# A change to a kernel

A Trainium2 kernel in raw Bass. Each change is traced through the code before it is run; then its result is given, and at the end why.

## The inputs

From the reference program:

~~~python
kernel_name = 'mk_flamingo_gated_d1_seqx_r2_12b81b'
~~~

The reference program's inputs, by name, type and shape:

~~~text
x: float32 [16, 512, 512]
ctx_2048: float32 [16, 512, 1024]
itok_Bx1_68_817: int32 [16, 1]
g_xattn: float32 [1]
g_ffn: float32 [1]
L0_xattn_b: float32 [512]
L0_ffn_w1: float32 [8, 512, 256]
L0_ffn_b1: float32 [8, 256]
L0_ffn_w2: float32 [8, 256, 512]
L0_ffn_b2: float32 [8, 512]
L0_ffn_centroids: float32 [8, 512]
L0_ffn_w_route: float32 [8, 512]
~~~

## The kernel

This version passes the check below. Parts that the changes do not touch are left out, as marked.

~~~python
from contextlib import ExitStack
import concourse.bass as bass
from concourse import mybir
F32 = mybir.dt.float32
F32R = mybir.dt.float32r
I32 = mybir.dt.int32
ALU = mybir.AluOpType
ACT = mybir.ActivationFunctionType
AX = mybir.AxisListType
P = 128
HG = 4
STEPS_IN_BODY = 8
LN_EPS = 1e-5
NORM_EPS = 1e-12
MASK = -1e12
ROUND = float(3 << 22)
RSQRT_BITS = float(0x5F3759DF)
FAR = float(1 << 20)
class Step:
    def __init__(self, rnd, l, groups):
        self.rnd, self.l, self.groups = rnd, l, groups
    def on(self, off):
        return self.rnd is not None or 0 <= self.l + off < self.groups
    def count(self, per, off, k):
        v = per * (self.l + off) + k
        return v if self.rnd is None else self.rnd * (per * STEPS_IN_BODY) + v
    def batch(self, per, off, k):
        v = per * ((self.l + off) // 4) + k
        return v if self.rnd is None else self.rnd * (per * STEPS_IN_BODY // 4) + v
    def pair(self, per, off, k):
        v = per * ((self.l + off) // 2) + k
        return v if self.rnd is None else self.rnd * (per * STEPS_IN_BODY // 2) + v
    def bpair(self, per, off, k):
        v = per * ((self.l + off) // 8) + k
        return v if self.rnd is None else self.rnd * (per * STEPS_IN_BODY // 8) + v
    def g(self, off=0):
        return (self.l + off) % 4
TURNS = [("T0", 3), ("XT", -5), ("T1", 3), ("MT", 1), ("T2", 3), ("RK", -6), ("T3", 3), ("OT", -1),
         ("T4", 3), ("LG", -5), ("T5", 3), ("T6", 3), ("T7", 3)]
FIRST, LAST = -8, 7
RSQRT_STEPS = 13
def rsqrt(dve, y, t, v, done, at):
    dve.tensor_scalar(y.bitcast(I32), v.bitcast(I32), -0.5, RSQRT_BITS, ALU.mult, ALU.add).then_inc(done, 1)
    for n in range(3):
        dve.wait_ge(done, at(4 * n + 1))
        dve.tensor_tensor(t, y, y, ALU.mult).then_inc(done, 1)
        dve.wait_ge(done, at(4 * n + 2))
        dve.tensor_tensor(t, t, v, ALU.mult).then_inc(done, 1)
        dve.wait_ge(done, at(4 * n + 3))
        dve.tensor_scalar(t, t, -0.5, 1.5, ALU.mult, ALU.add).then_inc(done, 1)
        dve.wait_ge(done, at(4 * n + 4))
        dve.tensor_tensor(y, y, t, ALU.mult).then_inc(done, 1)
    dve.wait_ge(done, at(RSQRT_STEPS))
def turn_table(groups):
    table, k = {}, 0
    for n in range(FIRST, groups + LAST):
        for name, off in TURNS:
            if 0 <= n + off < groups:
                table[(n, name)] = k
                k += 1
    return table
def flamingo_kernel(nc, x, ctx_in, lens, g_xattn, g_ffn, b_in, w1, b1, w2, b2, cent, w_route, out):
    B, S, D = x.shape
    E, _, DE = w1.shape
    H = 16
    DH = D // H
    NG = H // HG
    NT = S // P
    G = B * NG
    TOK = B * S
    KD = D // P
    KE = DE // P
    CAP = TOK
    BLK = 512
    LIST = E * CAP
    assert NG == 4 and NT == 4 and S == 512 and D == 512 and B % 2 == 0 and E == 8 and DH == 32
    W3 = 3 * DH
    LN2 = RSQRT_STEPS + 6
    LN1 = RSQRT_STEPS + 10
    turns = turn_table(G)
    per_round = len(TURNS) * STEPS_IN_BODY
    x_d = x.rearrange("b (i p) d -> b p i d", p=P)
    c_d = ctx_in.rearrange("b (i p) d -> b p i d", p=P)
    out_d = out.rearrange("b (i p) d -> b p i d", p=P)
    out_rows = out.rearrange("b s d -> (b s) d")
    xn_d = nc.dram_tensor("xn_rows", (TOK, D), F32).ap()
    bm_d = nc.dram_tensor("bias_mask_rows", (B, 2, S), F32).ap()
    list_d = nc.dram_tensor("expert_lists", (LIST + BLK, 2), I32).ap()
    tab_d = nc.dram_tensor("block_table", (P, 2), I32).ap()
    outer = ExitStack()
    with outer:
        def keep(name, shape, dt=F32):
            return outer.enter_context(nc.sbuf_tensor(name, shape, dt))
        def sem(name):
            return outer.enter_context(nc.semaphore(name))
        ident = keep("ident", [P, P])
        ones = keep("ones", [P, P])
        lower = keep("lower", [P, P])
        msum = keep("msum", [P, E])
        tab = keep("tab", [1, 2 * P + 2], I32)
        hold = keep("hold", [P, 9])
        with ExitStack() as ctx:
            def sb(name, shape, dt=F32):
                return ctx.enter_context(nc.sbuf_tensor(name, shape, dt))
            def ps(name, shape):
                return ctx.enter_context(nc.psum_tensor(name, shape, F32))
            stA = sb("stA", [P, 4, HG, S], F32R)
            stB = sb("stB", [P, 4, HG, S], F32R)
            rowQ = sb("rowQ", [P, 2, NT, HG, W3], F32R)
            rowK = sb("rowK", [P, 2, NT, HG, W3], F32R)
            xin = sb("xin", [P, 2, NT, D])
            kin = sb("kin", [P, 2, NT, D])
            vin = sb("vin", [P, 2, NT, D])
            xres = sb("xres", [P, 2, NT, D])
            prob = sb("prob", [P, 2, HG, S])
            xg = sb("xg", [P, 2, NT, P])
            attT = sb("attT", [P, 2, S])
            rden = sb("rden", [P, S])
            xn2 = sb("xn2", [P, 2, D])
            xT = sb("xT", [P, KD, P])
            st6 = sb("st6", [P, NT, 6])
            mv = sb("mv", [P, NT, 2])
            mean = sb("mean", [P, 2, NT])
            varx = sb("varx", [P, NT])
            varx2 = sb("varx2", [P, NT])
            rstd = sb("rstd", [P, 2, NT])
            mx = sb("mx", [P, NT, HG])
            nm = sb("nm", [P, NT, 2, HG], F32R)
            mT = sb("mT", [2 * HG, S], F32R)
            tanh_a = sb("tanh_a", [P, 1])
            tanh_f = sb("tanh_f", [P, 1])
            live = sb("live", [P, B])
# ... lines 133 to 156 left out
            with (nc.sbuf_tensor("len_i", [P, B], I32) as len_i,
                  nc.sbuf_tensor("len_f", [P, B], F32) as len_f,
                  nc.sbuf_tensor("len_c", [B, 2], I32) as len_c,
                  nc.sbuf_tensor("len_cf", [B, 2], F32) as len_cf,
                  nc.sbuf_tensor("kpos", [B, S], I32) as kpos,
                  nc.sbuf_tensor("b_split", [B, 2, S], F32R) as b_split,
                  nc.sbuf_tensor("gates_in", [P, 2], F32) as gates_in,
                  nc.sbuf_tensor("cn", [E, 3], F32) as cn,
                  nc.sbuf_tensor("empty", [P, LIST // P, 2], I32) as empty):
# ... lines 166 to 177 left out
                with nc.Block() as block:
                    @block.sync
                    def _(sp):
                        sp.dma_start(len_i[:, :], lens.rearrange("b a -> a b").to_broadcast([P, B])).then_inc(s_load, 16)
                        sp.dma_start(len_c[:, 0:1], lens).then_inc(s_load, 16)
                        sp.dma_start(b_row, b_in.rearrange("(a s) -> a s", a=1).to_broadcast([B, S])).then_inc(s_load, 16)
                        sp.dma_start(gates_in[:, 0:1], g_xattn.rearrange("(a s) -> a s", a=1).to_broadcast([P, 1])).then_inc(s_load, 16)
                        sp.dma_start(gates_in[:, 1:2], g_ffn.rearrange("(a s) -> a s", a=1).to_broadcast([P, 1])).then_inc(s_load, 16)
                        sp.dma_start(cen, cent).then_inc(s_load, 16)
                        sp.dma_start(wro, w_route).then_inc(s_load, 16)
                        sp.wait_ge(s_pool, 8)
                        sp.dma_start(list_d[0:LIST, :].rearrange("(p c) t -> p c t", p=P), empty[:, :, :]).then_inc(s_put, 16)
                        sp.dma_start(list_d[LIST:LIST + BLK, :].rearrange("(p c) t -> p c t", p=P),
                                     empty[:, 0:BLK // P, :]).then_inc(s_put, 16)
                        sp.wait_ge(s_dve, 12)
                        sp.dma_start(bm_d, b_split[:, :, :].bitcast(F32)).then_inc(s_put, 16)
                        sp.wait_ge(s_put, 48)
                    @block.gpsimd
                    def _(pool):
                        pool.memset(ident[:, :], 0.0).then_inc(s_pool, 1)
                        pool.memset(lower[:, :], 0.0).then_inc(s_pool, 1)
                        pool.memset(ones[:, :], 1.0).then_inc(s_pool, 1)
                        pool.memset(msum[:, :], 0.0).then_inc(s_pool, 1)
                        pool.iota(kpos[:, :], pattern=[[1, S]], base=0, channel_multiplier=0).then_inc(s_pool, 1)
                        pool.iota(eo_i[:, :], pattern=[[CAP, E]], base=-int(FAR), channel_multiplier=0).then_inc(s_pool, 1)
                        pool.iota(tok_i[:, :], pattern=[[0, 1]], base=0, channel_multiplier=1).then_inc(s_pool, 1)
                        pool.memset(empty[:, :, :], int(FAR)).then_inc(s_pool, 1)
                        pool.wait_ge(s_pool, 8)
                        pool.affine_select(out=ident[:, :], in_=ident[:, :], compare_op=ALU.not_equal, fill=1.0,
                                           base=0, pattern=[[-1, P]], channel_multiplier=1).then_inc(s_pool, 1)
                        pool.affine_select(out=lower[:, :], in_=lower[:, :], compare_op=ALU.is_ge, fill=1.0,
                                           base=0, pattern=[[-1, P]], channel_multiplier=1).then_inc(s_pool, 1)
                    @block.vector
                    def _(dve):
                        dve.memset(stA[96:P, :, :, :].bitcast(F32), 1.0)
                        dve.memset(stB[96:P, :, :, :].bitcast(F32), 1.0)
                        dve.wait_ge(s_load, 16 * 7)
                        dve.wait_ge(s_pool, 7)
                        dve.tensor_copy(len_f[:, :], len_i[:, :]).then_inc(s_dve, 1)
                        dve.tensor_copy(len_cf[:, 0:1], len_c[:, 0:1]).then_inc(s_dve, 1)
                        dve.tensor_copy(kpos_f, kpos[:, :]).then_inc(s_dve, 1)
                        dve.wait_ge(s_dve, 3)
                        dve.tensor_scalar(live[:, :], len_f[:, :], 1.0, None, ALU.is_ge).then_inc(s_dve, 1)
                        dve.tensor_scalar(len_cf[:, 1:2], len_cf[:, 0:1], 1.0, None, ALU.is_ge).then_inc(s_dve, 1)
                        dve.tensor_scalar(b_all, kpos_f, len_cf[:, 0:1], MASK, ALU.is_ge, ALU.mult).then_inc(s_dve, 1)
                        dve.tensor_tensor_reduce(cen2, cen, cen, 1.0, 0.0, ALU.mult, ALU.add,
                                                 cn[:, 0:1]).then_inc(s_dve, 1)
                        dve.wait_ge(s_dve, 7)
                        dve.tensor_tensor(kpos_f, b_all, b_row, ALU.add).then_inc(s_dve, 1)
                        dve.tensor_scalar(cn[:, 1:2], cn[:, 0:1], NORM_EPS * NORM_EPS, None, ALU.max).then_inc(s_dve, 1)
                        dve.wait_ge(s_dve, 9)
                        dve.tensor_scalar(b_all, kpos_f, len_cf[:, 1:2], None, ALU.mult).then_inc(s_dve, 1)
                        dve.wait_ge(s_dve, 10)
                        dve.tensor_copy(b_split[:, 0, :], b_all).then_inc(s_dve, 1)
                        dve.wait_ge(s_dve, 11)
                        dve.tensor_tensor(b_split[:, 1, :], b_all, b_split[:, 0, :].bitcast(F32),
                                          ALU.subtract).then_inc(s_dve, 1)
                        dve.tensor_copy(e_off[:, :], eo_i[:, :]).then_inc(s_dve, 1)
                        dve.tensor_copy(token[:, :], tok_i[:, :]).then_inc(s_dve, 1)
                        rsqrt(dve, cn[:, 0:1], cn[:, 2:3], cn[:, 1:2], s_dve, lambda k: 14 + k)
                        dve.tensor_scalar(cen2, cen, cn[:, 0:1], None, ALU.mult).then_inc(s_dve, 1)
                        dve.wait_ge(s_pe, 1)
                        dve.tensor_copy(routeT[:, :, :], psT[0][:, 0:KD * 2 * E].rearrange("p (k e) -> p k e", k=KD)).then_inc(s_dve, 1)
                    @block.scalar
                    def _(act):
                        act.wait_ge(s_load, 16 * 7)
                        act.activation(tanh_a[:, :], gates_in[:, 0:1], ACT.Tanh).then_inc(s_act, 1)
                        act.activation(tanh_f[:, :], gates_in[:, 1:2], ACT.Tanh).then_inc(s_act, 1)
                    @block.tensor
                    def _(pe):
                        pe.wait_ge(s_load, 16 * 7)
                        pe.wait_ge(s_pool, 10)
                        pe.wait_ge(s_dve, 15 + RSQRT_STEPS)
                        for k in range(KD):
                            pe.transpose(psT[0][:, 2 * E * k:2 * E * k + E], cen2[:, k * P:(k + 1) * P], ident[0:E, 0:E])
                            last = pe.transpose(psT[0][:, 2 * E * k + E:2 * E * k + 2 * E], wro[:, k * P:(k + 1) * P],
                                                ident[0:E, 0:E])
                        last.then_inc(s_pe, 1)
# ... lines 256 to 282 left out
            def turn_of(st, name, off=0):
                if st.rnd is None:
                    k = turns[(st.l + off, name)]
                    return k % 2, k // 2
                k = turns[(STEPS_IN_BODY + st.l + off, name)]
                return k % 2, st.rnd * (per_round // 2) + (k // 2 - per_round // 2)
            def put_turn(eng, st, name):
                i, before = turn_of(st, name)
                eng.wait_ge(s_took[i], before)
                return psT[i], s_turn[i]
            def take_turn(eng, st, name):
                i, before = turn_of(st, name)
                eng.wait_ge(s_turn[i], before + 1)
                return psT[i], s_took[i]
            def all_steps(eng, step):
                for n in range(FIRST, 8):
                    step(Step(None, n, G))
                with eng.Fori(1, G // STEPS_IN_BODY - 1) as rnd:
                    for l in range(STEPS_IN_BODY):
                        step(Step(rnd, l, G))
                for n in range(G - STEPS_IN_BODY, G + LAST):
                    step(Step(None, n, G))
            block = ctx.enter_context(nc.Block())
            @block.sync
            def _(sp):
                def step(st):
                    if st.g() == 0:
                        par = (st.l // 4) % 2
                        if st.on(8):
                            if st.rnd is not None or st.l >= 0:
                                sp.wait_ge(s_lo, st.count(2, 4, 0))
                            b = st.batch(1, 8, 0)
                            sp.dma_start(xin[:, par, :, :], x_d[bass.ds(b, 1)].rearrange("a p i d -> p (a i) d")).then_inc(s_x[par], 16)
                            sp.dma_start(kin[:, par, :, :], c_d[bass.ds(b, 1), :, :, 0:D].rearrange("a p i d -> p (a i) d")).then_inc(s_k[par], 16)
                        if st.on(0):
                            if st.rnd is not None or st.l >= 8:
                                sp.wait_ge(s_x1[par], st.bpair(16, 0, 0))
                                sp.wait_ge(s_ln2, st.count(LN2, -4, 0))
                            b = st.batch(1, 0, 0)
                            sp.dma_start(xres[:, par, :, :], x_d[bass.ds(b, 1)].rearrange("a p i d -> p (a i) d")).then_inc(s_res[par], 16)
                    if st.g() == 1 and st.on(4):
                        par = (st.l // 4 + 1) % 2
                        if st.rnd is not None or st.l >= 4:
                            sp.wait_ge(s_pv, st.batch(16, 0, 0))
                        b = st.batch(1, 4, 0)
                        sp.dma_start(vin[:, par, :, :], c_d[bass.ds(b, 1), :, :, D:2 * D].rearrange("a p i d -> p (a i) d")).then_inc(s_v[par], 16)
                    if st.on(3):
                        g = st.g(3)
                        if st.rnd is not None or st.l >= 1:
                            sp.wait_ge(s_qk, st.count(16, 0, 0))
                        b = st.batch(1, 3, 0)
                        for j in range(HG):
                            sp.dma_start(stA[96:98, g, j, :].bitcast(F32), bm_d[bass.ds(b, 1)].rearrange("a t s -> (a t) s")).then_inc(s_bm[g], 16)
                    if st.on(1):
                        i, before = turn_of(st, "MT")
                        sp.wait_ge(s_took[i], before + 1)
                        for t in range(2):
                            sp.dma_start(stB[98 + t:99 + t, st.g(1), :, :].bitcast(F32), mT[HG * t:HG * t + HG, :].bitcast(F32)).then_inc(s_md[(st.l + 1) % 2], 16)
                    if st.g() == 1 and st.on(-5):
                        par = (st.l // 4 + 1) % 2
                        i, before = turn_of(st, "OT", -1)
                        sp.wait_ge(s_took[i], before + 1)
                        b = st.batch(1, -4, 0)
                        sp.dma_start(out_d[bass.ds(b, 1)].rearrange("a p i d -> p (a i) d"), xres[:, par, :, :]).then_inc(s_x1[par], 16)
                    if st.on(-4):
                        sp.wait_ge(s_ln2, st.count(LN2, -4, LN2))
                        t = st.count(1, -4, 0)
                        sp.dma_start(xn_d.rearrange("(t p) d -> t p d", p=P)[bass.ds(t, 1)].rearrange("a p d -> (a p) d"),
                                     xn2[:, st.l % 2, :]).then_inc(s_xns[st.l % 2], 16)
                all_steps(sp, step)
                for i in range(2):
                    sp.wait_ge(s_x1[i], 16 * (B // 2))
                    sp.wait_ge(s_xns[i], 16 * (G // 2))
            @block.gpsimd
            def _(pool):
                def step(st):
                    if st.on(4):
                        r = st.l % 2
                        q3 = rowQ[:, r, :, :, :].rearrange("p i h c -> p (i h) c")
                        k3 = rowK[:, r, :, :, :].rearrange("p i h c -> p (i h) c")
                        pool.wait_ge(s_xg, st.count(4, 4, 4))
                        pool.wait_ge(s_hi, st.count(2, 4, 1))
                        pool.tensor_tensor(q3[:, :, 2 * DH:W3], xg[:, r, :, :].rearrange("p i (h c) -> p (i h) c", c=DH),
                                           q3[:, :, 0:DH].bitcast(F32), ALU.subtract).then_inc(s_lo, 1)
                        kpar = ((st.l + 4) // 4) % 2
                        ksrc = kin[:, kpar, :, st.g() * P:(st.g() + 1) * P]
                        pool.wait_ge(s_hi, st.count(2, 4, 2))
                        pool.tensor_tensor(rowK[:, r, :, :, DH:2 * DH], ksrc.rearrange("p i (h c) -> p i h c", c=DH),
                                           rowK[:, r, :, :, 0:DH].bitcast(F32), ALU.subtract).then_inc(s_lo, 1)
                    if st.on(-6):
                        r = st.l % 2
                        pool.wait_ge(s_disp, st.count(7, -6, 7))
                        if st.rnd is not None:
                            pool.tensor_tensor(hold[:, 3 + r:4 + r], ones[:, 0:1], ones[:, 0:1], ALU.add)
                        for e in range(E):
                            pool.indirect_dma_start(list_d, bass.IndirectOffsetOnAxis(ap=slot[:, r, e:e + 1], axis=0),
                                                    entry[:, r, e, :], None, bounds_check=LIST - 1,
                                                    oob_is_err=False).then_inc(s_list[r], 16)
                all_steps(pool, step)
                for i in range(2):
                    pool.wait_ge(s_list[i], 16 * E * (G // 2))
            @block.scalar
            def _(act):
                def evac_stack(st, k):
                    side, j, g = k % 2, k // 2, st.g(3)
                    if k == 0:
                        if st.rnd is not None or st.l >= 1:
                            act.wait_ge(s_qk, st.count(16, 0, 0))
                    bank, took = take_turn(act, st, f"T{k}")
                    dst = (stB, stA)[side]
                    act.activation(dst[0:W3, g, j, :], bank[0:W3, :], ACT.Copy).then_inc(took, 1)
                def step(st):
                    for s in range(16):
                        u, j = s // 4, s % 4
                        if st.on(0):
                            if j == 0 and (u >= 2 or st.rnd is not None or st.l >= 1):
                                act.wait_ge(s_pv, st.count(4, 0, u - 1))
                            act.wait_ge(s_qk, st.count(16, 0, s + 1))
                            act.activation(prob[:, u % 2, j, :], psS[j % 2][:, :], ACT.Exp).then_inc(s_exp, 1)
                        if j % 2 == 0 and st.on(3):
                            evac_stack(st, 2 * u + j // 2)
                        if s == 1 and st.on(-5):
                            bank, took = take_turn(act, st, "XT")
                            act.activation(xT[:, :, :].rearrange("p k t -> p (k t)"), bank[:, :], ACT.Copy).then_inc(took, 1)
                        if s == 3 and st.on(1):
                            if st.rnd is not None or st.l >= 0:
                                act.wait_ge(s_md[st.l % 2], st.pair(32, 0, 32))
                            bank, took = take_turn(act, st, "MT")
                            act.activation(mT[:, :], bank[0:2 * HG, :], ACT.Copy).then_inc(took, 1)
                        if s == 15 and st.on(-5):
                            act.wait_ge(s_route, st.count(5, -5, 5))
                            act.activation(expo[:, (st.l + 1) % 2, :], shifted[:, (st.l + 1) % 2, :], ACT.Exp).then_inc(s_gexp, 1)
                all_steps(act, step)
            @block.tensor
            def _(pe):
# ... lines 418 to 434 left out
                def turn_rows(st, k):
                    side, j = k % 2, k // 2
                    r = (st.l + 3) % 2
                    if k == 0:
                        pe.wait_ge(s_hi, st.count(2, 3, 2))
                        pe.wait_ge(s_lo, st.count(2, 3, 2))
                    bank, done = put_turn(pe, st, f"T{k}")
                    src = (rowQ, rowK)[side]
                    for i in range(NT):
                        last = pe.transpose(bank[0:W3, i * P:(i + 1) * P], src[:, r, i, j, :].bitcast(F32), ident[:, :])
                    last.then_inc(done, 1)
                def step(st):
                    for s in range(16):
                        u, j = s // 4, s % 4
                        if st.on(0):
# ... lines 450 to 454 left out
                            pe.matmul(psS[j % 2][:, :], stA[0:100, g, j, kt * P:(kt + 1) * P], stB[0:100, g, j, :],
                                      start=True, stop=True).then_inc(s_qk, 1)
                        if st.on(2):
                            i, g = s // 4, st.g(2)
# ... lines 459 to 465 left out
                            pe.matmul(psM[s % 2][:, :], stB[0:98, g, j, i * P:(i + 1) * P], stA[0:98, g, j, :],
                                      start=True, stop=True).then_inc(s_m, 1)
                        if j == 1:
                            if u > 0 and st.on(0):
# ... lines 470 to 487 left out
                        if s == 5 and st.on(-6):
# ... lines 489 to 492 left out
                            pe.matmul(bank[:, 0:E], lower[:, :], mask[:, st.l % 2, :], start=True, stop=False)
                            pe.matmul(bank[:, 0:E], ones[:, :], msum[:, :], start=False, stop=True).then_inc(done, 1)
                        if s == 7 and st.on(-1):
                            pe.wait_ge(s_norm, st.count(2, -1, 2))
# ... lines 497 to 509 left out
            def _(dve):
                def ln2(st, part):
                    i, par = st.g(), ((st.l + 4) // 4) % 2
                    src = xres[:, par, i, :]
                    if part == 0:
# ... lines 515 to 521 left out
                        dve.wait_ge(s_ln2, st.count(LN2, -4, 2))
                        dve.tensor_scalar(varb[:, 0:1], mvb[:, 1:2], LN_EPS, None, ALU.add).then_inc(s_ln2, 1)
                        dve.tensor_copy(varb[:, 1:2], mvb[:, 1:2]).then_inc(s_ln2, 1)
                        dve.wait_ge(s_ln2, st.count(LN2, -4, 4))
                        rsqrt(dve, rsb[:, :], rst[:, :], varb[:, :], s_ln2, lambda k: st.count(LN2, -4, 4 + k))
                        dve.tensor_scalar(nrm[:, 1:2], mvb[:, 1:2], rsb[:, 1:2], float(D) ** 0.5, ALU.mult, ALU.mult).then_inc(s_ln2, 1)
                    else:
# ... lines 529 to 531 left out
                        dve.tensor_scalar(nrm[:, 0:1], nrm[:, 1:2], rsb[:, 0:1], NORM_EPS, ALU.mult, ALU.max)
                        dve.tensor_scalar(xn2[:, st.l % 2, :], src, mvb[:, 0:1], rsb[:, 0:1], ALU.subtract, ALU.mult).then_inc(s_ln2, 1)
                def route(st):
                    r = (st.l + 1) % 2
# ... lines 536 to 543 left out
                    dve.scalar_tensor_tensor(out=logit[:, :], in0=lg[:, 0:E], scalar=gsum[:, 1:2], in1=lg[:, E:2 * E],
                                             op0=ALU.mult, op1=ALU.add).then_inc(s_route, 1)
                    dve.wait_ge(s_route, c(2))
                    dve.memset(hold[:, 1:2], 0.0)
                    dve.max(top8[:, :], logit[:, :]).then_inc(s_route, 1)
                    dve.wait_ge(s_route, c(3))
                    dve.tensor_scalar(mask[:, r, :], logit[:, :], top8[:, 1:2], None, ALU.is_ge).then_inc(s_route, 1)
                    dve.tensor_scalar(shifted[:, r, :], logit[:, :], top8[:, 0:1], None, ALU.subtract).then_inc(s_route, 1)
                def dispatch(st):
                    r = st.l % 2
# ... lines 554 to 561 left out
                    bank, took = take_turn(dve, st, "RK")
                    dve.tensor_tensor(slot_f[:, :], bank[:, 0:E], e_off[:, :], ALU.add).then_inc(took, 1)
                    dve.wait_ge(s_disp, c(1))
                    dve.reciprocal(gsum[:, 0:1], gsum[:, 0:1]).then_inc(s_disp, 1)
                    b, before = turn_of(st, "RK")
                    dve.wait_ge(s_took[b], before + 1)
                    dve.tensor_tensor(slot_f[:, :], slot_f[:, :], mask[:, r, :], ALU.mult).then_inc(s_disp, 1)
                    dve.tensor_tensor(msum[:, :], msum[:, :], mask[:, r, :], ALU.add).then_inc(s_msum, 1)
                    dve.wait_ge(s_disp, c(2))
                    dve.tensor_scalar(entry[:, r, :, 1].bitcast(F32), chosen[:, :], gsum[:, 0:1], tanh_f[:, 0:1],
                                      ALU.mult, ALU.mult).then_inc(s_disp, 1)
                    dve.wait_ge(s_disp, c(3))
                    dve.tensor_scalar(slot[:, r, :], slot_f[:, :], FAR, None, ALU.add).then_inc(s_disp, 1)
                    dve.tensor_scalar(entry[:, r, :, 0], mask[:, r, :], 0.0, token[:, 0:1], ALU.mult, ALU.add).then_inc(s_disp, 1)
                    dve.wait_ge(s_disp, c(6))
                    dve.tensor_scalar(token[:, :], token[:, :], float(P), None, ALU.add).then_inc(s_disp, 1)
                def stats(st, i):
                    par = (st.l // 4) % 2
# ... lines 580 to 585 left out
                    if i == NT - 1:
                        dve.wait_ge(s_stat, st.batch(LN1, 8, 8))
                        dve.tensor_copy(mean[:, par, :], mv[:, :, 0])
                        dve.tensor_scalar(varx[:, :], mv[:, :, 1], LN_EPS, None, ALU.add).then_inc(s_stat, 1)
                        dve.wait_ge(s_stat, st.batch(LN1, 8, 9))
                        rsqrt(dve, rstd[:, par, :], varx2[:, :], varx[:, :], s_stat, lambda k: st.batch(LN1, 8, 9 + k))
                        dve.tensor_scalar(rstd[:, par, :], rstd[:, par, :], live[:, bass.ds(st.batch(1, 8, 0), 1)],
                                          float(DH) ** -0.5, ALU.mult, ALU.mult).then_inc(s_stat, 1)
                def rows(st, part):
                    r, g, par = st.l % 2, st.g(), ((st.l + 4) // 4) % 2
                    if part == 0:
# ... lines 597 to 599 left out
                        for i in range(NT):
                            dve.tensor_scalar(xg[:, r, i, :], xin[:, par, i, g * P:(g + 1) * P], mean[:, par, i:i + 1],
                                              rstd[:, par, i:i + 1], ALU.subtract, ALU.mult).then_inc(s_xg, 1)
                    if part == 1:
                        if st.rnd is not None or st.l + 4 >= 2:
# ... lines 605 to 617 left out
                def step(st):
                    for s in range(16):
# ... lines 620 to 641 left out
                        if s == 8 and st.on(-1):
# ... lines 643 to 647 left out
                            dve.scalar_tensor_tensor(out=dst, in0=bank[:, :].rearrange("p (i d) -> p i d", i=NT),
                                                     scalar=tanh_a[:, 0:1], in1=dst, op0=ALU.mult, op1=ALU.add).then_inc(took, 1)
                        if s == 9 and st.on(-5):
                            route(st)
# ... lines 652 to 657 left out
                    if st.on(2):
# ... lines 659 to 664 left out
                        dve.scalar_tensor_tensor(out=nm[:, :, 1, :], in0=mx[:, :, :], scalar=-1.0,
                                                 in1=nm[:, :, 0, :].bitcast(F32), op0=ALU.mult, op1=ALU.subtract).then_inc(s_nm, 1)
                all_steps(dve, step)
        with ExitStack() as ctx:
            def sb(name, shape, dt=F32):
                return ctx.enter_context(nc.sbuf_tensor(name, shape, dt))
            def ps(name, shape):
                return ctx.enter_context(nc.psum_tensor(name, shape, F32))
            NS = BLK // P
            w1s = sb("w1s", [P, 2, KD, DE])
            w2s = sb("w2s", [P, 2, KE, D])
            b1s = sb("b1s", [P, 2, KE])
            b2s = sb("b2s", [P, 2, D])
            ids = sb("ids", [P, 2, NS, 2], I32)
# ... lines 679 to 684 left out
            nblk = sb("nblk", [P, E])
            cum = sb("cum", [P, 2, E])
            qcol_i = sb("qcol_i", [P, 1], I32)
            qcol = sb("qcol", [P, 1])
            before = sb("before", [P, E])
            scr8 = sb("scr8", [P, E])
            place = sb("place", [P, 6])
            tab_i = sb("tab_i", [P, 2], I32)
            banks = [ps(f"bankb{i}", [P, 512]) for i in range(8)]
            psT, psH, psY = banks[0:2], banks[2:4], banks[4:8]
            t_pe = sem("table_counts")
            t_dve = sem("table_steps")
            t_pool = sem("table_iota")
            t_sp = sem("table_moved")
            with nc.Block() as block:
                @block.tensor
                def _(pe):
                    pe.matmul(psT[0][:, 0:E], ones[:, :], msum[:, :], start=True, stop=True).then_inc(t_pe, 1)
                @block.gpsimd
                def _(pool):
                    pool.iota(qcol_i[:, :], pattern=[[0, 1]], base=0, channel_multiplier=1).then_inc(t_pool, 1)
                @block.vector
                def _(dve):
                    done = 0
                    def then(ins):
                        nonlocal done
                        done += 1
                        ins.then_inc(t_dve, 1)
                        dve.wait_ge(t_dve, done)
                    dve.memset(rows[:, :, :, :], 0.0)
                    dve.wait_ge(t_pe, 1)
                    dve.wait_ge(t_pool, 1)
                    then(dve.tensor_copy(qcol[:, :], qcol_i[:, :]))
                    then(dve.tensor_scalar(cnt[:, :], psT[0][:, 0:E], (BLK - 1) / 2.0, 1.0 / BLK, ALU.add, ALU.mult))
                    then(dve.tensor_scalar(cnt[:, :], cnt[:, :], ROUND, None, ALU.add))
                    then(dve.tensor_scalar(nblk[:, :], cnt[:, :], ROUND, None, ALU.subtract))
                    then(dve.tensor_copy(cum[:, 0, :], nblk[:, :]))
                    src = 0
                    for k in (1, 2, 4):
                        then(dve.tensor_copy(cum[:, 1 - src, 0:k], cum[:, src, 0:k]))
                        then(dve.tensor_tensor(cum[:, 1 - src, k:E], cum[:, src, k:E], cum[:, src, 0:E - k], ALU.add))
                        src = 1 - src
                    then(dve.tensor_scalar(before[:, :], cum[:, src, :], qcol[:, 0:1], None, ALU.is_le))
                    then(dve.tensor_reduce(place[:, 0:1], before[:, :], AX.X, ALU.add))
                    then(dve.tensor_tensor_reduce(scr8[:, :], before[:, :], nblk[:, :], 1.0, 0.0, ALU.mult, ALU.add,
                                                  place[:, 1:2]))
                    then(dve.tensor_tensor(place[:, 2:3], qcol[:, :], place[:, 1:2], ALU.subtract))
                    then(dve.tensor_scalar(place[:, 2:3], place[:, 2:3], float(BLK), None, ALU.mult))
                    then(dve.tensor_scalar(place[:, 3:4], place[:, 0:1], float(CAP), place[:, 2:3], ALU.mult, ALU.add))
                    then(dve.tensor_scalar(tab_i[:, 0:1], place[:, 3:4], float(LIST), None, ALU.min))
                    then(dve.tensor_scalar(tab_i[:, 1:2], place[:, 0:1], float(E - 1), None, ALU.min))
                    then(dve.tensor_scalar(place[:, 4:5], cum[:, src, E - 1:E], 0.5, 0.25, ALU.mult, ALU.add))
                    then(dve.tensor_scalar(place[:, 5:6], place[:, 4:5], ROUND, None, ALU.add))
                    then(dve.tensor_scalar(tab[0:1, 2 * P:2 * P + 1], place[0:1, 5:6], ROUND, None, ALU.subtract))
                @block.sync
                def _(sp):
                    sp.wait_ge(t_dve, 19)
                    sp.dma_start(tab_d, tab_i[:, :]).then_inc(t_sp, 16)
                    sp.wait_ge(t_sp, 16)
                    sp.dma_start(tab[0:1, 0:2 * P], tab_d.rearrange("(a q) t -> a (q t)", a=1)).then_inc(t_sp, 16)
                    sp.wait_ge(t_sp, 32)
            f_ids = [sem(f"ids_loaded{i}") for i in range(2)]
            f_w = [sem(f"weights_loaded{i}") for i in range(2)]
            f_rows = [sem(f"rows_gathered{i}") for i in range(2)]
            f_add = [sem(f"rows_added{i}") for i in range(2)]
            f_hold = sem("pool_held")
            f_xt = sem("rows_turned")
            f_xs = sem("turned_taken")
            f_h = sem("hidden_ready")
            f_g = sem("gelu_done")
            f_y = sem("out_ready")
            f_s = sem("bias_added")
            f_o = sem("gate_applied")
            def rounds(eng):
                n = eng.value_load(tab[0:1, 2 * P:2 * P + 1], min_val=1, max_val=P // 2)
                return eng.Fori(0, n)
            with nc.Block() as block:
                @block.sync
                def _(sp):
                    with rounds(sp) as r:
                        for h in range(2):
                            sp.wait_ge(f_add[h], r * (16 * NS))
                            start = sp.value_load(tab[0:1, bass.ds(r * 4 + 2 * h, 1)], min_val=0, max_val=LIST)
                            expert = sp.value_load(tab[0:1, bass.ds(r * 4 + (2 * h + 1), 1)], min_val=0, max_val=E - 1)
                            sp.dma_start(ids[:, h, :, :], list_d[bass.ds(start, BLK), :].rearrange("(c p) t -> p c t", p=P)).then_inc(f_ids[h], 16)
                            sp.dma_start(w1s[:, h, :, :], w1[bass.ds(expert, 1)].rearrange("a (k p) n -> p (a k) n", p=P)).then_inc(f_w[h], 16)
                            sp.dma_start(b1s[:, h, :], b1[bass.ds(expert, 1)].rearrange("a (k p) -> p (a k)", p=P),
                                         allow_slow_non_contiguous=True).then_inc(f_w[h], 16)
                            sp.dma_start(w2s[:, h, :, :], w2[bass.ds(expert, 1)].rearrange("a (k p) n -> p (a k) n", p=P)).then_inc(f_w[h], 16)
                            sp.dma_start(b2s[:, h, :], b2[bass.ds(expert, 1), :].to_broadcast([P, D])).then_inc(f_w[h], 16)
                @block.gpsimd
                def _(pool):
                    with rounds(pool) as r:
                        for h in range(2):
                            pool.wait_ge(f_hold, r * 4 + h)
                            pool.wait_ge(f_ids[h], r * 16 + 16)
                            pool.wait_ge(f_xt, r * 8)
                            pool.tensor_tensor(hold[:, 5:6], ones[:, 0:1], ones[:, 0:1], ALU.add).then_inc(f_hold, 1)
                            for c in range(NS):
                                pool.indirect_dma_start(rows[:, h, c, :], None, xn_d,
                                                        bass.IndirectOffsetOnAxis(ap=ids[:, h, c, 0:1], axis=0),
                                                        bounds_check=TOK - 1, oob_is_err=False).then_inc(f_rows[h], 16)
                        for h in range(2):
                            pool.wait_ge(f_hold, r * 4 + (2 + h))
                            pool.wait_ge(f_o, r * 8 + (4 * h + 4))
                            if h == 0:
                                pool.wait_ge(f_add[1], r * (16 * NS))
                            else:
                                pool.wait_ge(f_add[0], r * (16 * NS) + 16 * NS)
                            pool.tensor_tensor(hold[:, 5:6], ones[:, 0:1], ones[:, 0:1], ALU.add).then_inc(f_hold, 1)
                            for c in range(NS):
                                pool.indirect_dma_start(out_rows, bass.IndirectOffsetOnAxis(ap=ids[:, h, c, 0:1], axis=0),
                                                        yout[:, h, c, :], None, bounds_check=TOK - 1, oob_is_err=False,
                                                        compute_op=ALU.add).then_inc(f_add[h], 16)
                        pool.wait_ge(f_add[1], r * (16 * NS) + 16 * NS)
                @block.tensor
                def _(pe):
                    with rounds(pe) as r:
                        for h in range(2):
                            pe.wait_ge(f_rows[h], r * (16 * NS) + 16 * NS)
                            for k in range(KD):
                                pe.wait_ge(f_xs, r * 8 + (4 * h + k - 1) if 4 * h + k >= 1 else r * 8)
                                for c in range(NS):
                                    last = pe.transpose(psT[k % 2][:, c * P:(c + 1) * P], rows[:, h, c, k * P:(k + 1) * P], ident[:, :])
                                last.then_inc(f_xt, 1)
                            pe.wait_ge(f_w[h], r * 64 + 64)
                            for m in range(KE):
                                if m == 0:
                                    pe.wait_ge(f_g, r * 4 + 2 * h)
                                for k in range(KD):
                                    if m == 0:
                                        pe.wait_ge(f_xs, r * 8 + (4 * h + k + 1))
                                    last = pe.matmul(psH[m][:, :], w1s[:, h, k, m * P:(m + 1) * P], xTb[:, h, k, :],
                                                     start=(k == 0), stop=(k == KD - 1))
                                last.then_inc(f_h, 1)
                            for m in range(KE):
                                pe.wait_ge(f_g, r * 4 + (2 * h + m + 1))
                                for c in range(NS):
                                    if m == 0:
                                        pe.wait_ge(f_s, r * 8 + (4 * h - 4 + c + 1) if h else r * 8)
                                    last = pe.matmul(psY[c][:, :], hT[:, h, m, c * P:(c + 1) * P], w2s[:, h, m, :],
                                                     start=(m == 0), stop=(m == KE - 1))
                                    if m == KE - 1:
                                        last.then_inc(f_y, 1)
                @block.scalar
                def _(act):
                    with rounds(act) as r:
                        for h in range(2):
                            for k in range(KD):
                                act.wait_ge(f_xt, r * 8 + (4 * h + k + 1))
                                if k == 0:
                                    act.wait_ge(f_h, r * 4)
                                act.activation(xTb[:, h, k, :], psT[k % 2][:, :], ACT.Copy).then_inc(f_xs, 1)
                            act.wait_ge(f_w[h], r * 64 + 64)
                            for m in range(KE):
                                act.wait_ge(f_h, r * 4 + (2 * h + m + 1))
                                if m == 0:
                                    act.wait_ge(f_y, r * 8)
                                act.activation(hT[:, h, m, :], psH[m][:, :], ACT.Gelu, bias=b1s[:, h, m:m + 1]).then_inc(f_g, 1)
                @block.vector
                def _(dve):
                    with rounds(dve) as r:
                        for h in range(2):
                            dve.wait_ge(f_w[h], r * 64 + 64)
                            dve.wait_ge(f_add[h], r * (16 * NS))
                            for c in range(NS):
                                dve.wait_ge(f_y, r * 8 + (4 * h + c + 1))
                                dve.tensor_tensor(ysum[:, c % 2, :], psY[c][:, :], b2s[:, h, :], ALU.add).then_inc(f_s, 1)
                                dve.wait_ge(f_s, r * 8 + (4 * h + c + 1))
                                dve.tensor_scalar(yout[:, h, c, :], ysum[:, c % 2, :], ids[:, h, c, 1:2].bitcast(F32), None,
                                                  ALU.mult).then_inc(f_o, 1)
_INS = ['x', 'ctx_2048', 'itok_Bx1_68_817', 'g_xattn', 'g_ffn', 'L0_xattn_b', 'L0_ffn_w1', 'L0_ffn_b1',
        'L0_ffn_w2', 'L0_ffn_b2', 'L0_ffn_centroids', 'L0_ffn_w_route']
def kernel(**inputs):
    import numpy as _np
    import concourse.bacc as _bacc
    from concourse import mybir as _mybir
    from concourse.bass_utils import run_bass_kernel_spmd as _run
    nc = _bacc.Bacc("TRN2", target_bir_lowering=False, num_devices=1)
    arrays, args = {}, []
    for name in _INS:
        a = _np.ascontiguousarray(inputs[name])
        arrays[f"in_{name}_dram"] = a
        args.append(nc.dram_tensor(f"in_{name}_dram", a.shape, _mybir.dt.from_np(a.dtype), kind="ExternalInput").ap())
    shape = inputs['x'].shape
    args.append(nc.dram_tensor("out_0_dram", shape, _mybir.dt.float32, kind="ExternalOutput").ap())
    flamingo_kernel(nc, *args)
    r = _run(nc, [arrays], core_ids=[0])
    return r.results[0]["out_0_dram"]
~~~

## The check

Each version is built for the chip and then run in the instruction-level simulator with its race detector on. The run must end, and the outputs must be finite and agree with the reference within bounds. A version can fail by a data race, a semaphore race, a deadlock, NaN or inf, wrong values, a read of memory that it has not written, or a refusal by the build. The simulator fills memory that was never written with NaN and refuses most reads of bytes that still belong to an earlier tile.

## Change 1, to the kernel above

~~~diff
--- before.py
+++ after.py
@@ -97,8 +97,9 @@
         ones = keep("ones", [P, P])
         lower = keep("lower", [P, P])
         msum = keep("msum", [P, E])
-        tab = keep("tab", [1, 2 * P + 2], I32)
+        tab = keep("tab", [1, 2 * P + 5], I32)
         hold = keep("hold", [P, 9])
+        N_ROUNDS = 2 * P + 4
         with ExitStack() as ctx:
             def sb(name, shape, dt=F32):
                 return ctx.enter_context(nc.sbuf_tensor(name, shape, dt))
@@ -712,6 +713,9 @@
                         ins.then_inc(t_dve, 1)
                         dve.wait_ge(t_dve, done)
                     dve.memset(rows[:, :, :, :], 0.0)
+                    for t in range(2):
+                        dve.memset(tab[0:1, 2 * (P + t):2 * (P + t) + 1], LIST)
+                        dve.memset(tab[0:1, 2 * (P + t) + 1:2 * (P + t) + 2], E - 1)
                     dve.wait_ge(t_pe, 1)
                     dve.wait_ge(t_pool, 1)
                     then(dve.tensor_copy(qcol[:, :], qcol_i[:, :]))
@@ -735,7 +739,7 @@
                     then(dve.tensor_scalar(tab_i[:, 1:2], place[:, 0:1], float(E - 1), None, ALU.min))
                     then(dve.tensor_scalar(place[:, 4:5], cum[:, src, E - 1:E], 0.5, 0.25, ALU.mult, ALU.add))
                     then(dve.tensor_scalar(place[:, 5:6], place[:, 4:5], ROUND, None, ALU.add))
-                    then(dve.tensor_scalar(tab[0:1, 2 * P:2 * P + 1], place[0:1, 5:6], ROUND, None, ALU.subtract))
+                    then(dve.tensor_scalar(tab[0:1, N_ROUNDS:N_ROUNDS + 1], place[0:1, 5:6], ROUND, None, ALU.subtract))
                 @block.sync
                 def _(sp):
                     sp.wait_ge(t_dve, 19)
@@ -755,59 +759,73 @@
             f_y = sem("out_ready")
             f_s = sem("bias_added")
             f_o = sem("gate_applied")
-            def rounds(eng):
-                n = eng.value_load(tab[0:1, 2 * P:2 * P + 1], min_val=1, max_val=P // 2)
-                return eng.Fori(0, n)
+            adds = [(f_hold, 6), (f_xt, 2 * KD), (f_xs, 2 * KD), (f_h, 2 * KE), (f_g, 2 * KE), (f_y, 2 * NS),
+                    (f_s, 2 * NS), (f_o, 2 * NS)]
             with nc.Block() as block:
                 @block.sync
                 def _(sp):
+                    for start_of, count in adds:
+                        sp.sem_inc(start_of, count)
+            def rounds(eng):
+                n = eng.value_load(tab[0:1, N_ROUNDS:N_ROUNDS + 1], min_val=1, max_val=P // 2)
+                return eng.Fori(1, n + 1)
+            with nc.Block() as block:
+                @block.sync
+                def _(sp):
+                    def load(h, at):
+                        start = sp.value_load(tab[0:1, bass.ds(at, 1)], min_val=0, max_val=LIST)
+                        expert = sp.value_load(tab[0:1, bass.ds(at + 1, 1)], min_val=0, max_val=E - 1)
+                        sp.dma_start(ids[:, h, :, :], list_d[bass.ds(start, BLK), :].rearrange("(c p) t -> p c t", p=P)).then_inc(f_ids[h], 16)
+                        sp.dma_start(w1s[:, h, :, :], w1[bass.ds(expert, 1)].rearrange("a (k p) n -> p (a k) n", p=P)).then_inc(f_w[h], 16)
+                        sp.dma_start(b1s[:, h, :], b1[bass.ds(expert, 1)].rearrange("a (k p) -> p (a k)", p=P),
+                                     allow_slow_non_contiguous=True).then_inc(f_w[h], 16)
+                        sp.dma_start(w2s[:, h, :, :], w2[bass.ds(expert, 1)].rearrange("a (k p) n -> p (a k) n", p=P)).then_inc(f_w[h], 16)
+                        sp.dma_start(b2s[:, h, :], b2[bass.ds(expert, 1), :].to_broadcast([P, D])).then_inc(f_w[h], 16)
+                    load(0, 0)
+                    load(1, 2)
                     with rounds(sp) as r:
                         for h in range(2):
-                            sp.wait_ge(f_add[h], r * (16 * NS))
-                            start = sp.value_load(tab[0:1, bass.ds(r * 4 + 2 * h, 1)], min_val=0, max_val=LIST)
-                            expert = sp.value_load(tab[0:1, bass.ds(r * 4 + (2 * h + 1), 1)], min_val=0, max_val=E - 1)
-                            sp.dma_start(ids[:, h, :, :], list_d[bass.ds(start, BLK), :].rearrange("(c p) t -> p c t", p=P)).then_inc(f_ids[h], 16)
-                            sp.dma_start(w1s[:, h, :, :], w1[bass.ds(expert, 1)].rearrange("a (k p) n -> p (a k) n", p=P)).then_inc(f_w[h], 16)
-                            sp.dma_start(b1s[:, h, :], b1[bass.ds(expert, 1)].rearrange("a (k p) -> p (a k)", p=P),
-                                         allow_slow_non_contiguous=True).then_inc(f_w[h], 16)
-                            sp.dma_start(w2s[:, h, :, :], w2[bass.ds(expert, 1)].rearrange("a (k p) n -> p (a k) n", p=P)).then_inc(f_w[h], 16)
-                            sp.dma_start(b2s[:, h, :], b2[bass.ds(expert, 1), :].to_broadcast([P, D])).then_inc(f_w[h], 16)
+                            sp.wait_ge(f_hold, r * 6 + (3 * h + 3))
+                            load(h, r * 4 + 2 * h)
                 @block.gpsimd
                 def _(pool):
+                    def carry_wait():
+                        pool.tensor_tensor(hold[:, 5:6], ones[:, 0:1], ones[:, 0:1], ALU.add).then_inc(f_hold, 1)
+                    def gather(h):
+                        for c in range(NS):
+                            pool.indirect_dma_start(rows[:, h, c, :], None, xn_d,
+                                                    bass.IndirectOffsetOnAxis(ap=ids[:, h, c, 0:1], axis=0),
+                                                    bounds_check=TOK - 1, oob_is_err=False).then_inc(f_rows[h], 16)
+                    pool.wait_ge(f_ids[0], 16)
+                    gather(0)
                     with rounds(pool) as r:
                         for h in range(2):
-                            pool.wait_ge(f_hold, r * 4 + h)
-                            pool.wait_ge(f_ids[h], r * 16 + 16)
-                            pool.wait_ge(f_xt, r * 8)
-                            pool.tensor_tensor(hold[:, 5:6], ones[:, 0:1], ones[:, 0:1], ALU.add).then_inc(f_hold, 1)
-                            for c in range(NS):
-                                pool.indirect_dma_start(rows[:, h, c, :], None, xn_d,
-                                                        bass.IndirectOffsetOnAxis(ap=ids[:, h, c, 0:1], axis=0),
-                                                        bounds_check=TOK - 1, oob_is_err=False).then_inc(f_rows[h], 16)
-                        for h in range(2):
-                            pool.wait_ge(f_hold, r * 4 + (2 + h))
-                            pool.wait_ge(f_o, r * 8 + (4 * h + 4))
-                            if h == 0:
-                                pool.wait_ge(f_add[1], r * (16 * NS))
-                            else:
-                                pool.wait_ge(f_add[0], r * (16 * NS) + 16 * NS)
-                            pool.tensor_tensor(hold[:, 5:6], ones[:, 0:1], ones[:, 0:1], ALU.add).then_inc(f_hold, 1)
+                            pool.wait_ge(f_hold, r * 6 + 3 * h)
+                            pool.wait_ge(f_ids[1 - h], r * 16 + 16 * h)
+                            pool.wait_ge(f_xt, r * (2 * KD) + KD * h)
+                            carry_wait()
+                            gather(1 - h)
+                            pool.wait_ge(f_hold, r * 6 + (3 * h + 1))
+                            pool.wait_ge(f_o, r * (2 * NS) + (NS * h + NS))
+                            carry_wait()
                             for c in range(NS):
                                 pool.indirect_dma_start(out_rows, bass.IndirectOffsetOnAxis(ap=ids[:, h, c, 0:1], axis=0),
                                                         yout[:, h, c, :], None, bounds_check=TOK - 1, oob_is_err=False,
                                                         compute_op=ALU.add).then_inc(f_add[h], 16)
-                        pool.wait_ge(f_add[1], r * (16 * NS) + 16 * NS)
+                            pool.wait_ge(f_hold, r * 6 + (3 * h + 2))
+                            pool.wait_ge(f_add[h], r * (16 * NS))
+                            carry_wait()
                 @block.tensor
                 def _(pe):
                     with rounds(pe) as r:
                         for h in range(2):
-                            pe.wait_ge(f_rows[h], r * (16 * NS) + 16 * NS)
+                            pe.wait_ge(f_rows[h], r * (16 * NS))
                             for k in range(KD):
                                 pe.wait_ge(f_xs, r * 8 + (4 * h + k - 1) if 4 * h + k >= 1 else r * 8)
                                 for c in range(NS):
                                     last = pe.transpose(psT[k % 2][:, c * P:(c + 1) * P], rows[:, h, c, k * P:(k + 1) * P], ident[:, :])
                                 last.then_inc(f_xt, 1)
-                            pe.wait_ge(f_w[h], r * 64 + 64)
+                            pe.wait_ge(f_w[h], r * 64)
                             for m in range(KE):
                                 if m == 0:
                                     pe.wait_ge(f_g, r * 4 + 2 * h)
@@ -835,7 +853,7 @@
                                 if k == 0:
                                     act.wait_ge(f_h, r * 4)
                                 act.activation(xTb[:, h, k, :], psT[k % 2][:, :], ACT.Copy).then_inc(f_xs, 1)
-                            act.wait_ge(f_w[h], r * 64 + 64)
+                            act.wait_ge(f_w[h], r * 64)
                             for m in range(KE):
                                 act.wait_ge(f_h, r * 4 + (2 * h + m + 1))
                                 if m == 0:
@@ -845,8 +863,8 @@
                 def _(dve):
                     with rounds(dve) as r:
                         for h in range(2):
-                            dve.wait_ge(f_w[h], r * 64 + 64)
-                            dve.wait_ge(f_add[h], r * (16 * NS))
+                            dve.wait_ge(f_w[h], r * 64)
+                            dve.wait_ge(f_hold, r * 6 + (3 * h - 3))
                             for c in range(NS):
                                 dve.wait_ge(f_y, r * 8 + (4 * h + c + 1))
                                 dve.tensor_tensor(ysum[:, c % 2, :], psY[c][:, :], b2s[:, h, :], ALU.add).then_inc(f_s, 1)
~~~

### Trace

1. The diff, hunk by hunk.
 - `tab` grows from 258 to 261 int32 columns; `N_ROUNDS = 260`.
 - Vector memsets `tab` columns 256..259 with LIST and E-1.
 - The round count moves from column 256 to 260.
 - A new block of `sp.sem_inc` presets f_hold 6, f_xt 8, f_xs 8, f_h 4, f_g 4, f_y 8, f_s 8, f_o 8. `rounds` becomes `Fori(1, n + 1)`.
 - SP: `load(0, 0)` and `load(1, 2)` ahead of the loop; in the loop `load(h, r*4 + 2*h)` after f_hold.
 - Pool: `gather(0)` ahead of the loop; in the loop gather(1-h), scatter h, a wait on f_add[h], and three carries per half.
 - PE, ScalarE, Vector: f_rows and f_w thresholds lose one term; Vector swaps f_add for f_hold.

2. Table bytes. `tab_d` fills columns 0..255 by DMA. The memsets write 256, 258 (LIST) and 257, 259 (E-1). The last `then` writes 260. These ranges are disjoint, so missing waits among them do no harm. The last round has r = n ≤ 64; its largest read is 4*64+2+1 = 259, written and within 261. If the loop's bound covered r = 65, the index would be 263. The old loop with n ≤ 64 would likewise have reached 4*64+3 = 259 in 258 columns if its end were counted, so a checker that accepts the old form takes the end as exclusive. Readers come in a later block, which is how the other table columns are handed over too. For q past the last block, place[0] is 8, so the start is clipped to LIST; `list_d[LIST:LIST+BLK]` exists and holds FAR.

3. Are the presets the right size? Per round: f_xt gets 2*KD = 8, f_xs 8, f_y 8, f_s 8, f_o 8. `psH` has two banks and is indexed by m, the waits use `r * 4 + 2 * h`, so KE = 2; f_h and f_g get 4. f_hold gets 3 carries times 2 halves = 6. At r = 1 every unchanged formula sees its old r = 0 value plus one round, exactly the preset. The increments lie in their own block, before any engine waits on them. No loop increment can stand in for one.

4. Pool, round 1, by hand. Prologue: f_ids[0] ≥ 16, gather(0) takes f_rows[0] to 64. h=0: f_hold ≥ 6 (preset), f_ids[1] ≥ 16 (prologue load), f_xt ≥ 8 (preset); carry, 7; gather(1) takes f_rows[1] to 64. Then f_hold ≥ 7, f_o ≥ 12 (8 plus four gate steps); carry, 8; scatter 0; f_hold ≥ 8, f_add[0] ≥ 64; carry, 9. h=1: f_hold ≥ 9, f_ids[0] ≥ 32, f_xt ≥ 12; carry, 10; gather(0); f_o ≥ 16; carry, 11; scatter 1; f_add[1] ≥ 64; carry, 12.

5. Does f_ids[0] ≥ 32 close a cycle? SP issues load(0, 4) after f_hold ≥ 6+3 = 9, already reached at the end of h=0. Load(1, 6) needs 12, reached at the end of the round. Round 2, h=0 asks f_hold ≥ 12, f_ids[1] ≥ 32 and f_xt ≥ 16, all supplied by round 1. A middle round repeats this. PE in h=0 needs f_rows[0] ≥ 64r, gathered in round r-1's h=1; PE in h=1 needs f_rows[1] ≥ 64r, gathered before scatter 0. No cycle.

6. Can load(h) overwrite bytes in use? It waits for 6r+3h+3, the third carry of half h. That follows f_add[h] full, so the scatter has read ids[h] and yout[h]. The scatter follows f_o, thus Vector's reads of b2s[h] and ids[h]; each follows f_y, thus PE's w2s reads and, in PE's ordered matmuls, w1s reads; PE followed f_g, thus ScalarE's b1s read. PE also waited for f_rows[h], so the gather had read ids[h]. All readers are covered.

7. Can a prefetch gather overwrite rows still being transposed? Gather(0) in h=1 waits f_xt ≥ 8r+4, all four h=0 groups of transposes. Gather(1) in h=0 waits f_xt ≥ 8r, the previous round's end. `xTb` keeps its f_h ≥ 4r guard; `hT` keeps f_y ≥ 8r.

8. Vector dropped its direct f_add wait. The new one is 6r+3h-3 = 6(r-1)+3h+3: the third carry of the same half in the previous round, after its f_add wait. At r=1 it asks 3 and 6, both covered by the preset, with yout unused before. Round 2, h=0 asks 9, which is after scatter 0. The yout reuse is ordered.

9. Accumulating scatters. The Trainium skill's DMA page says an accumulate loses a write that lands between its read and write, so the same row under two experts needs completion waits. Scatter 0 is waited to 64r before the carry that lets h=1 continue; scatter 1 is waited to 64r before the next round. The removed f_add cross waits and end wait are replaced. The final scatter completes before Pool leaves.

10. Counters that receive early increments. Could an engine be late for f_w[h] ≥ 64r while the next load adds to it? The next load follows f_o for that half, and by then PE, ScalarE and Vector have each passed that wait. On f_rows[0], the next gather needs PE past its own wait. On f_ids, one load per half is in flight when waited. The four f_w transfers share one counter but are waited only at their full sum of 64. The DMA page's full-count warning is met.

11. Pool's prologue gather has no carry after `pool.wait_ge(f_ids[0], 16)`. The wait is still on the issuing queue directly before those DMAs, with a constant threshold, so ids[0] is landed before issue. `hold[:, 5:6]` writes are separated by f_hold waits at 6r+3h, +1 and +2.

12. The last round leaves load(0), gather(0) and load(1) beyond the final block. Their list indices are FAR, or table entries clipped to LIST; expert is at most E-1. gather(0) waits for its ids. Nothing consumes f_rows[0], the last f_w or f_ids[1]; these DMAs only write SBUF nobody reads afterwards. Output rows are unaffected. How the build treats unfinished loads at kernel end is not shown, and the Trainium skill does not say; this is residual risk. `rows` was zeroed, so skipped gathers leave finite data.

13. Weighing. Every threshold balances in rounds 1, 2 and last, and each buffer reuse has a completion chain. The riskiest new access is SP reloading ids and weights ahead; it is closed by `sp.wait_ge(f_hold, r * 6 + (3 * h + 3))`. The tail prefetches and `sem_inc` with counts above one are the remaining uncertainty. The forecast is a pass.

Verdict before the run: it passes the check (chance of passing: 82 in 100).

### Result

The version failed with a semaphore race.

~~~text
SemaphoreRace: The program ends on core 0 but no engine of the core is ordered after these semaphore increments. Wait for each on core 0 before the program ends (a plain Pool drain also waits for Pool's own DMAs):
  semaphore $151 ids_loaded1: SP (I-12733) (incremented it to 304)
  semaphore $152 weights_loaded0: SP (I-12684) (incremented it to 1168), SP (I-12689) (incremented it to 1184), SP (I-12690) (incremented it to 1200), SP (I-12695) (incremented it to 1216)
  semaphore $153 weights_loaded1: SP (I-12738) (incremented it to 1168), SP (I-12743) (incremented it to 1184), SP (I-12744) (incremented it to 1200), SP (I-12749) (incremented it to 1216)
~~~

## Trying a fix

Step 12 names these tail loads. With 18 rounds, `ids_loaded1` at 304 is 19 times 16, and both `weights_loaded` counters at 1216 are 19 times 64. The last loads need full-count waits; SP, their issuer, can place them after its two loads in each round.

~~~diff
--- before.py
+++ after.py
@@ -788,4 +788,7 @@
                             sp.wait_ge(f_hold, r * 6 + (3 * h + 3))
                             load(h, r * 4 + 2 * h)
+                        sp.wait_ge(f_ids[1], r * 16 + 16)
+                        for h in range(2):
+                            sp.wait_ge(f_w[h], r * 64 + 64)
                 @block.gpsimd
                 def _(pool):
~~~

In round 18 the waits ask 304 and 1216, exactly the full counts, so SP ends after every listed increment. SP itself issues each later increment, so none overtakes a wait, and a load in flight needs no other engine, so no cycle forms. Pool already waits for the last `ids_loaded0`. The final unconsumed gather on `f_rows[0]` rests on the Pool drain that the message mentions; a hidden second fault is the smaller risk. Chance of passing: 88 in 100.

The patched version passed the check.

The run confirms that waits by SP on the three listed semaphores close the race; it was not run on a chip. The patch cures the fault but adds more order than needed: each next `load(0, ...)` now also waits for the previous `load(1, ...)` to land its weights, so the overlap of those two loads is given up. SP could wait once after the loop instead, with counts computed from `n`; that version was not run.

## Why change 1 failed

The rule comes from the message: before the program ends, some engine must be ordered after each DMA increment that SP causes. Here that holds even for data that nothing reads. The earlier kernel met it inside each round, where PE, ScalarE and Vector waited for `r * 64 + 64` and Pool for `r * 16 + 16`. The surplus transfers write only SBUF that nothing reads later, apart from `ids[0]`, which the surplus `gather(0)` reads after its wait; whether a late increment harms a chip's kernel end or next run is not run.

The trace in hindsight. Step 12 correctly listed the tail: "Nothing consumes f_rows[0], the last f_w or f_ids[1]". It then left the end of the program as "residual risk" instead of asking which engine waits for those increments. Step 13 said that every threshold balances in the last round, although `f_w[0]`, `f_w[1]`, `f_ids[1]` and `f_rows[0]` end one load or gather above their last waits, and it still forecast a pass. Step 10 checked the full sum of 64 per load only for loads that have a consumer.

The arithmetic was available before the run: n + 1 loads against a last threshold of `r * 64`, and `pe.wait_ge(f_w[h], r * 64 + 64)` removed by the diff. The printed code also shows completions being collected at ends: `sp.wait_ge(s_put, 48)`, the waits on `s_x1`, `s_xns` and `s_list` after `all_steps`, and Pool's old closing wait on `f_add[1]`. These point to the rule without stating it.

The presets of step 3 and the reload chain of step 6 hold, and the patched version keeps those lines.

To carry over. When loads are moved ahead of a loop so that the last round prefetches without a consumer, compare each semaphore's final total with the largest value waited for before the program ends, and where the total is larger, ask what else is ordered after the surplus increments. This checker rejected SP's unwaited DMA increments even though the data they announce is never used; by its message, a plain Pool drain also waits for Pool's own DMAs.
